# A change to a kernel

A Trainium2 kernel in raw Bass. Each change is traced through the code before it is run; then its result is given, and at the end why.

## The kernel

This version passes the check below. Parts that the changes do not touch are left out, as marked.

~~~python
import concourse.bass as bass
from concourse import mybir
from contextlib import ExitStack
def early_fusion_kernel(nc: bass.Bass, patches, txt, convT, conv_bias, cls, pos, inT, dw_w, dw_b, xpT, dtT, dt_b,
                        a_logs, d_skip, outT, router_w, router_b, w1, w2, w3, out):
    f32, bf16, u32, i32 = mybir.dt.float32, mybir.dt.bfloat16, mybir.dt.uint32, mybir.dt.int32
    ALU, ACT, AX = mybir.AluOpType, mybir.ActivationFunctionType, mybir.AxisListType
    B = patches.shape[0]
    KC = patches.shape[2]
    NPOS = patches.shape[3]
    NTXT = txt.shape[1]
    D = txt.shape[2]
    DH = D // 2
    L = NPOS + NTXT
    J = outT.shape[1]
    NS = a_logs.shape[2]
    RANK = (dtT.shape[0] - 64) if dtT.shape[0] > 64 else dtT.shape[0]
    E = router_w.shape[2]
    HID = w1.shape[3]
    HC = HID // 128
    T = B * L
    EPS = 1e-5
    ROWS = [(NPOS + 1) // 2, NPOS // 2, NTXT]
    OFF = [0, ROWS[0], NPOS]
    R0 = ROWS[0]
    NT = (T + 127) // 128
    NX = (NT * 128 - E) // 128 + E
# ... lines 28 to 35 stand in the diff
            return top.enter_context(nc.semaphore(name))
        def sb(stack, name, shape, dt=f32):
            return stack.enter_context(nc.sbuf_tensor(name, shape, dt))
# ... lines 39 to 45 stand in the diff
        emb_bias = sb(s1, "emb_bias", [R0, 2, D])
        xt = [sb(s1, f"xt{p}", [128, KC, NPOS]) for p in range(2)]
        h0 = [sb(s1, f"h0_{p}", [R0, 3, D]) for p in range(2)]
        xn = [sb(s1, f"xn{p}", [R0, 3, D]) for p in range(2)]
        hnT = [sb(s1, f"hnT{p}", [DH, 2, L]) for p in range(2)]
# ... lines 51 to 64 left out
        inT_s = sb(s2, "inT_s", [DH, 2, 2 * J * 128])
        xpT_s = sb(s2, "xpT_s", [128, J, xpT.shape[2]])
        dtT_s = sb(s2, "dtT_s", [dtT.shape[0], J * 128])
        outT_s = sb(s2, "outT_s", [128, J, D])
# ... lines 69 to 77 left out
        hx = [sb(s2, f"hx{p}", [DH, 2, L]) for p in range(2)]
        hres = [sb(s2, f"hres{p}", [R0, 3, D]) for p in range(2)]
# ... lines 80 to 101 left out
        y_ps = ps(ps2, "y_ps", [128, J, 512])
        misc = ps(ps2, "misc", [128, 512])
        s2.close()
        ps2.close()
        s3 = ExitStack()
# ... lines 107 to 119 stand in the diff
        best = sb(s3, "best", [128, NT])
        prob = sb(s3, "prob", [128, NT])
        onehot = sb(s3, "onehot", [128, NT, E])
        tri = sb(s3, "tri", [128, 128])
        ones = sb(s3, "ones", [128, 128])
        rank_e = sb(s3, "rank_e", [128, NT, E])
        cnt = sb(s3, "cnt", [128, E, NT])
        cum = sb(s3, "cum", [128, E, NT + 1])
        tot_i = sb(s3, "tot_i", [128, E], i32)
        pad_f = sb(s3, "pad_f", [128, E])
        ends = sb(s3, "ends", [128, E + 1])
        prio = sb(s3, "prio", [128, E])
        slot_f = sb(s3, "slot_f", [128, NT])
        slot_u = sb(s3, "slot_u", [128, NT], u32)
# ... lines 134 to 140 stand in the diff
        actT = [sb(s3, f"actT{p}", [128, HC, 128]) for p in range(2)]
        ys = [sb(s3, f"ys{p}", [128, D], bf16) for p in range(2)]
        yr = sb(s3, "yr", [128, NT, D], bf16)
        s3.close()
        ps3 = ExitStack()
        tr3 = ps(ps3, "tr3", [128, 2, 512])
# ... lines 147 to 150 left out
        TB = 512 // E
        NB = (NT + TB - 1) // TB
        lg_ps = up_ps[:, 0, :, :]
# ... lines 154 to 158 left out
        gp_set = sem("gp_set")
# ... lines 160 to 196 left out
        hcg_full = sem("hcg_full")
        hcg_free = sem("hcg_free")
        skip_ok = sem("skip_ok")
        gated = sem("gated")
# ... lines 201 to 207 stand in the diff
        sqrt2 = sem("sqrt2")
        xn2_ok = sem("xn2_ok")
        tr2_ok = sem("tr2_ok")
        x2T_ok = sem("x2T_ok")
        lg_ok = sem("lg_ok")
# ... lines 213 to 216 left out
        xs_in = [sem(f"xs_in{p}") for p in range(2)]
        xsT_ps = sem("xsT_ps")
        xsT_ok = sem("xsT_ok")
        up_ok = sem("up_ok")
        g1_ok = sem("g1_ok")
        act_ok = sem("act_ok")
        actT_ps = sem("actT_ps")
        actT_ok = sem("actT_ok")
        dn_ok = sem("dn_ok")
# ... lines 226 to 237 stand in the diff
        ROUTE_LT = NB + 3
        ROUTE_HOT = NB + 5
        ROUTE_ALL = ROUTE_HOT + 2 + 2 * NB + 1 + E + 3 + 2 + 5 + E + 1
        block = top.enter_context(nc.Block())
# ... lines 242 to 251 left out
        def use_count(i, n):
# ... lines 253 to 259 left out
            if isinstance(i, int) and i == B:
                return NF + len(USES) * (B - 1) + n
            return NF + len(USES) * i - NO + n
        def uses_at(i, unit, place):
            found = []
            for n, (a, b, kind, j, k) in enumerate(USES):
                if (a, b) == (unit, place) and not (is_first(i) if kind == "o" else is_last(i)):
                    found.append((n, kind, j, k))
# ... lines 268 to 274 left out
        def t_of(t, n):
            return not isinstance(t, int) or 0 <= t < n
        def t_in(t):
            return t_of(t, NX)
        def in_pairs(eng, n, step):
            for t in range(2):
                step(t, t)
            with eng.Fori(1, n // 2) as g:
                for p in range(2):
                    step(2 * g + p, p)
            if n % 2:
                step(n - 1, 0)
# ... lines 287 to 296 left out
        def _(sp):
# ... lines 298 to 317 left out
            with sp.Fori(0, B // 2 - 1) as g:
# ... lines 319 to 327 left out
            for p in range(2):
                sp.wait_ge(hn_out[p], 16 * (B // 2))
                sp.wait_ge(h0_out[p], 16 * (B // 2))
            for dst, src in ((inT_s, inT), (xpT_s, xpT), (dtT_s, dtT), (outT_s, outT), (dww, dw_w), (dwb, dw_b),
# ... lines 332 to 342 stand in the diff
                sp.dma_start(hres[p][:, :, :].rearrange("r t d -> r (t d)"), h0_d[i]).then_inc(hres_in[p], 16)
            def store_h1(i, p, count):
                sp.wait_ge(misc_free, count)
                for t in range(3):
                    sp.dma_start(h1_d[bass.ds(L * i + OFF[t], ROWS[t])], hres[p][0:ROWS[t], t, :])\
                      .then_inc(h1_out[p], 16)
            def body(i, p, g):
                if not is_last(i):
                    if not is_first(i):
                        first = isinstance(i, int) and i == 1
                        sp.wait_ge(misc_full, use_count(None if first else i - 2, Z_LAST) + 1)
                    load_hx(i + 1, 1 - p)
                if not (isinstance(i, int) and i < 2):
# ... lines 356 to 363 left out
            if B > 4:
                with sp.Fori(1, B // 2 - 1) as g:
# ... lines 366 to 369 left out
            for p in range(2):
                sp.wait_ge(h1_out[p], 48 * (B // 2))
            sp.wait_ge(misc_free, use_count(B, NO))
            sp.wait_ge(zero_out, 32 if PADDED else 16)
# ... lines 374 to 382 stand in the diff
            def load_xs(t, p):
                sp.dma_start(xs[p][:, :], sorted_x[bass.ds(128 * t, 128)]).then_inc(xs_in[p], 16)
# ... lines 385 to 393 stand in the diff
                    next_xs(2 * g + p, p)
            if NX % 2:
# ... lines 396 to 413 stand in the diff
                             pattern=[[-1, 128]], channel_multiplier=1).then_inc(gp_set, 1)
            gp.wait_ge(hnT_ok, B)
            gp.wait_ge(xn_ok, B)
            for p in range(2):
                gp.wait_ge(hn_out[p], 16 * (B // 2))
                gp.wait_ge(h0_out[p], 16 * (B // 2))
            gp.memset(sel[:, :, :], 0.0).then_inc(gp_set, 1)
            for part in range(3):
                gp.wait_ge(gp_set, 3 + part)
                gp.affine_select(out=sel[:, :, :], in_=sel[:, :, :], compare_op=ALU.not_equal, fill=1.0,
                                 base=-32 * part, pattern=[[-1, 2 * NS], [0, 128]], channel_multiplier=1)\
                  .then_inc(gp_set, 1)
            for buf in (dA[0], dA[1], h_s):
                gp.memset(buf[:, :, :, 0:1], 0.0).then_inc(pads, 1)
            def split_bc(i, k, p):
                base = 4 * (2 * (0 if i is None else i + 1) + k)
# ... lines 430 to 433 left out
                gp.tensor_tensor(rest1[64:96, :], bcf[64:96, k, :], lo, ALU.subtract).then_inc(split, 1)
                gp.tensor_tensor(mid[64:96, :], bcf[64:96, k, :], lo, ALU.subtract).then_inc(split, 1)
                gp.tensor_tensor(hi, bcf[32:64, k, :], hi, ALU.subtract).then_inc(split, 1)
                gp.wait_ge(split, base + 2)
                gp.tensor_tensor(lo, rest1[64:96, :], mid[64:96, :], ALU.subtract).then_inc(split, 1)
                gp.wait_ge(split, base + 4)
            def delta_du(i, k, p):
# ... lines 441 to 443 left out
                gp.tensor_tensor(delta[:, k, :, :], relx[:, :, :], absx[:, :, :], ALU.add).then_inc(delta_ok, 1)
# ... lines 445 to 449 left out
                gp.tensor_tensor(du[p][:, k, :, :], delta[:, k, :, :], u_s[:, :, :], ALU.mult).then_inc(du_ok, 1)
            def times_b(i, unit, p):
# ... lines 452 to 454 left out
                for j in range(J):
                    if not (isinstance(U, int) and U == 0):
                        gp.wait_ge(hcg_full, J * (U - 1) + j + 1)
                    gp.tensor_tensor(h_s[:, j, 0:2, 1:L + 1], gb[:, :, :],
                                     du[p][:, k, j:j + 1, :].to_broadcast([128, 2, L]), ALU.mult).then_inc(dbu_g, 1)
# ... lines 460 to 487 left out
            if B > 2:
                with gp.Fori(0, B // 2 - 1) as g:
# ... lines 490 to 492 left out
            gp.wait_ge(h1_in[0], 16)
            gp.memset(ones[:, :], 1.0).then_inc(gp_set, 1)
            gp.wait_ge(gp_set, 7)
            gp.affine_select(out=tri[:, :], in_=ones[:, :], compare_op=ALU.is_gt, fill=0.0, base=0,
                             pattern=[[1, 128]], channel_multiplier=-1).then_inc(gp_set, 1)
            gp.iota(start_f[:, :], pattern=[[128, NX]], base=0, channel_multiplier=0,
# ... lines 499 to 517 stand in the diff
                act.wait_ge(st_chain, 11 * i + 10)
                act.activation(rt[p][:, :], sd[p][:, 4, :], ACT.Sqrt).then_inc(sqrt_ok, 1)
                act.wait_ge(tr_ok, i + 1)
                if not (isinstance(i, int) and i < 2):
                    act.wait_ge(hn_out[p], 16 * g)
                act.activation(hnT[p][:, :, :], tr_ps[0:DH, p, :, 0:L], ACT.Copy).then_inc(hnT_ok, 1)
            ln1(0, 0, 0)
            ln1(1, 1, 0)
            with act.Fori(1, B // 2) as g:
# ... lines 527 to 531 left out
            def take(i, n, kind, j, k, p):
# ... lines 533 to 535 left out
                if kind == "x":
# ... lines 537 to 541 left out
                elif kind == "o":
                    act.activation(hres[p][0:ROWS[j], j, :], misc[0:ROWS[j], 0:D], ACT.Copy).then_inc(misc_free, 1)
                elif kind == "z":
# ... lines 545 to 547 left out
                elif kind == "dt":
# ... lines 549 to 602 left out
            def body(i, p):
                for unit in range(4):
# ... lines 605 to 610 left out
                    for place in "abcde":
                        for n, kind, j, k in uses_at(i, unit, place):
                            take(i, n, kind, j, k, 1 - p)
# ... lines 614 to 622 left out
            for n, kind, j, k in front_uses():
                if kind == "dt":
                    silu(0, None)
                take(None, n, kind, j, k, 0)
# ... lines 627 to 630 left out
            if B > 2:
                with act.Fori(0, B // 2 - 1) as g:
                    body(2 * g + 1, 1)
                    body(2 * g + 2, 0)
            body(B - 1, 1)
            for t in range(NO):
# ... lines 637 to 649 stand in the diff
                act.wait_ge(xsT_ps, t + 1)
                if not (isinstance(t, int) and t < 2):
                    act.wait_ge(up_ok, t - 1)
                act.activation(xsT[p][:, :, :], tr3[0:DH, p, 0:256].rearrange("p (a b) -> p a b", a=2),
                               ACT.Copy).then_inc(xsT_ok, 1)
            def expert(t, p, g):
                if t_in(t):
                    act.wait_ge(up_ok, t + 1)
                    if not (isinstance(t, int) and t < 2):
                        act.wait_ge(act_ok, t - 1)
                    act.activation(g1[p][:, :], up_ps[:, p, 0, :], ACT.Silu).then_inc(g1_ok, 1)
                if t_in(t + 2):
                    xsT_copy(t + 2, p)
                if t_in(t - 1):
                    act.wait_ge(actT_ps, t)
                    if not (isinstance(t, int) and t < 3):
# ... lines 666 to 672 left out
        def _(pe):
            def embed(i, p, g):
                pe.wait_ge(xt_in[p], 16 * g + 16)
                if not (isinstance(i, int) and i < 2):
                    pe.wait_ge(h0_ok, i - 1)
                for t in range(2):
                    for c in range(KC):
                        mm = pe.matmul(emb_ps[0:ROWS[t], p, t, 0:D], xt[p][:, c, OFF[t]:OFF[t] + ROWS[t]],
                                       convT_s[:, c, :], start=(c == 0), stop=(c == KC - 1))
                mm.then_inc(emb_mm, 1)
            def transpose1(i, p):
# ... lines 684 to 686 left out
                for t in range(3):
                    for h in range(2):
                        mm = pe.transpose(tr_ps[0:DH, p, h, OFF[t]:OFF[t] + ROWS[t]],
                                          xn[p][0:ROWS[t], t, DH * h:DH * h + DH], ident[0:ROWS[t], 0:ROWS[t]])
                mm.then_inc(tr_ok, 1)
            pe.wait_ge(w1_in, 16 * W1_DMAS)
            pe.wait_ge(gp_set, 2)
# ... lines 694 to 705 left out
            def put(i, n, kind, j, k, p, g):
# ... lines 707 to 710 left out
                if kind == "x" or kind == "z":
# ... lines 712 to 714 left out
                    for h in range(2):
                        mm = pe.matmul(misc[:, 0:L], inT_s[:, h, c0:c0 + 128], hx[p][:, h, :],
                                       start=(h == 0), stop=(h == 1))
                elif kind == "dt" or kind == "bc":
# ... lines 719 to 723 left out
                    for jj in range(J):
                        mm = pe.matmul(misc[0:m, 0:L], xpT_s[:, jj, c0:c0 + m], u_s[:, jj, :],
                                       start=(jj == 0), stop=(jj == J - 1))
                elif kind == "p":
                    r = slice(64 * k, 64 * k + RANK)
                    mm = pe.matmul(misc[:, 0:L], dtT_s[r, 128 * j:128 * j + 128], dt_in[r, :], start=True, stop=True)
                elif kind == "o":
# ... lines 731 to 733 left out
                    for jj in range(J):
                        mm = pe.matmul(misc[0:ROWS[j], 0:D], yg[:, jj, OFF[j]:OFF[j] + ROWS[j]], outT_s[:, jj, :],
                                       start=(jj == 0), stop=False)
                    mm = pe.matmul(misc[0:ROWS[j], 0:D], ident[0:ROWS[j], 0:ROWS[j]], hres[p][0:ROWS[j], j, :],
                                   start=False, stop=True)
                mm.then_inc(misc_full, 1)
            def broadcast(slot, p, unit, c, pair, done):
                k, half = unit // 2, unit % 2
                for m in range(2):
                    n = c * NS + half * HN + 2 * pair + m
                    mm = pe.matmul(bc_ps[:, slot, m, 0:L], sel[:, n, :], bcs[p][:, k, :], start=True, stop=True)
                mm.then_inc(done, 1)
            def add(i, unit, n):
# ... lines 747 to 752 left out
                for m in range(2):
                    x = hc[:, (ND * unit + r) % RING, m, :] if who == "d" else hcg[:, r, m, :]
                    mm = pe.matmul(y_ps[:, r % J, 0:L], ident[:, :], x, start=False,
                                   stop=unit == 3 and who == "d" and r >= ND - J and m == 1)
                mm.then_inc(hc_free if who == "d" else hcg_free, 1)
# ... lines 758 to 761 left out
            def skip(i):
                if not is_first(i):
                    pe.wait_ge(gated, 3 * i)
                for j in range(J):
                    mm = pe.matmul(y_ps[:, j, 0:L], diag_d[:, j, :], u_s[:, j, :], start=True, stop=False)
                mm.then_inc(skip_ok, 1)
# ... lines 768 to 772 left out
            def body(i, p, g):
                for unit in range(4):
# ... lines 775 to 814 left out
                    for n in range(2):
                        add(i, unit, n)
                    pe.wait_ge(hc_full, ND * U + J)
                    broadcast(1, p, unit, 1, 3, bc_full)
                    add(i, unit, 2)
            pe.wait_ge(w2_in, 16 * W2_DMAS)
            pe.wait_ge(set2, 3 + J)
            pe.wait_ge(gp_set, 6)
            pe.wait_ge(hnT_ok, B)
            for n, kind, j, k in front_uses():
                put(None, n, kind, j, k, 0, 0)
# ... lines 826 to 828 left out
            if B > 2:
                with pe.Fori(0, B // 2 - 1) as g:
                    body(2 * g + 1, 1, g)
                    body(2 * g + 2, 0, g + 1)
            body(B - 1, 1, B // 2 - 1)
            add_before(B, 0, 3, 12)
# ... lines 835 to 859 stand in the diff
            for ops, out_ps in ((tri, [lg_ps[:, n, :] for n in range(2)]), (ones, [b[:, :] for b in cnt_ps])):
                for n in range(NB):
                    a, b = 512 * n, min(512 * n + 512, NT * E)
                    mm = pe.matmul(out_ps[n][:, 0:b - a], ops[:, :], oh[:, a:b], start=True, stop=True)
            mm.then_inc(rank_ok, 1)
            pe.wait_ge(route, ROUTE_ALL)
            def expert_of(t):
                return pe.value_load(texp_i[0:1, bass.ds(t, 1)], min_val=0, max_val=E - 1)
            def transpose_x(t, p, g):
                pe.wait_ge(xs_in[p], 16 * g + 16)
                if not (isinstance(t, int) and t < 2):
                    pe.wait_ge(xsT_ok, t - 1)
                for h in range(2):
                    mm = pe.transpose(tr3[0:DH, p, 128 * h:128 * h + 128], xs[p][:, DH * h:DH * h + DH], ident[:, :])
                mm.then_inc(xsT_ps, 1)
            def expert(t, p, g):
                if t_in(t):
                    e = expert_of(t)
                    pe.wait_ge(xsT_ok, t + 1)
                    if not (isinstance(t, int) and t < 2):
                        pe.wait_ge(act_ok, t - 1)
                    for n, w in enumerate((w1_s, w2_s)):
                        for h in range(2):
                            mm = pe.matmul(up_ps[:, p, n, :], xsT[p][:, h, :],
                                           w[:, h, bass.ds(e, 1), :].rearrange("p o h -> p (o h)"),
                                           start=(h == 0), stop=(h == 1))
                    mm.then_inc(up_ok, 1)
                if t_in(t + 2):
                    transpose_x(t + 2, p, g + 1)
                if t_in(t - 1):
# ... lines 890 to 892 left out
                    for c in range(HC):
                        mm = pe.transpose(at_ps[:, 128 * c:128 * c + 128], act_s[1 - p][:, 128 * c:128 * c + 128],
                                          ident[:, :])
                    mm.then_inc(actT_ps, 1)
                if t_in(t - 2):
# ... lines 898 to 901 left out
                    for c in range(HC):
                        mm = pe.matmul(dn_ps[:, 0:D], actT[p][:, c, :],
                                       w3_s[:, c, bass.ds(e, 1), :].rearrange("p o h -> p (o h)"),
                                       start=(c == 0), stop=(c == HC - 1))
                    mm.then_inc(dn_ok, 1)
# ... lines 907 to 911 left out
        def _(dve):
# ... lines 913 to 920 left out
            def embed(i, p, g):
# ... lines 922 to 930 left out
                for t in range(3):
                    dve.bn_stats(bst[p][:, t, :], h0[p][:, t, :]).then_inc(st_chain, 1)
# ... lines 933 to 935 left out
                dve.tensor_tensor(total, me, mo, ALU.add).then_inc(st_chain, 1)
                dve.tensor_tensor(diff, me, mo, ALU.subtract).then_inc(st_chain, 1)
                dve.tensor_tensor(sq, se, so, ALU.add).then_inc(st_chain, 1)
                dve.wait_ge(st_chain, 11 * i + 6)
                dve.tensor_scalar(mean, total, 0.5, None, ALU.mult).then_inc(st_chain, 1)
                dve.tensor_tensor(diff, diff, diff, ALU.mult).then_inc(st_chain, 1)
                dve.tensor_scalar(var, sq, 1.0 / D, EPS, ALU.mult, ALU.add).then_inc(st_chain, 1)
                dve.wait_ge(st_chain, 11 * i + 9)
                dve.scalar_tensor_tensor(var, diff, 0.25, var, ALU.mult, ALU.add).then_inc(st_chain, 1)
# ... lines 945 to 961 left out
            dve.tensor_scalar(a_neg[:, :, :], a_neg[:, :, :], -1.0, None, ALU.mult).then_inc(set2, 1)
            dve.tensor_tensor(dsum[:, :], dsk[:, 0:J], dsk[:, J:2 * J], ALU.add).then_inc(set2, 1)
            dve.wait_ge(set2, 3)
            dve.wait_ge(gp_set, 2)
            for j in range(J):
                dve.tensor_scalar(diag_d[:, j, :], ident[:, :], dsum[:, j:j + 1], None, ALU.mult).then_inc(set2, 1)
            dve.wait_ge(pads, 3)
            def conv(i):
                nxt = 0 if i is None else i + 1
                for j in range(J):
                    dve.wait_ge(misc_free, use_count(i, j) + 1)
                    dve.scalar_tensor_tensor(xc[:, j, 1:L], xraw[:, j, 0:L - 1], dww[:, j, 0:1], xc[:, j, 1:L],
                                             ALU.mult, ALU.add).then_inc(xc_left, 1)
                for j in range(J):
                    dve.wait_ge(xc_left, J * nxt + j + 1)
                    dve.scalar_tensor_tensor(xc[:, j, 0:L - 1], xraw[:, j, 1:L], dww[:, j, 2:3], xc[:, j, 0:L - 1],
                                             ALU.mult, ALU.add).then_inc(xc_ok, 1)
            def gate(i, p):
# ... lines 980 to 983 left out
                for j in range(J):
                    dve.tensor_tensor(yg[:, j, :], y_ps[:, j, 0:L], z_s[p][:, j, :], ALU.mult).then_inc(gated, 1)
            def body(i, p):
                for unit in range(4):
# ... lines 988 to 1000 left out
                    for j in range(J):
# ... lines 1002 to 1008 left out
                        dve.tensor_tensor_scan(b, a, b, 0.0, ALU.mult, ALU.add).then_inc(scan_ok, 1)
                        if unit == 0 and j == 1 and not is_first(i):
                            gate(i - 1, 1 - p)
                    for q in range(1, DP + 1):
                        dve.wait_ge(bc_full, 2 * DP * U + DP + q)
                        for j in range(J):
# ... lines 1015 to 1018 left out
                            if not (isinstance(n, int) and n <= 0):
                                dve.wait_ge(hc_free, n)
                            dve.tensor_tensor(hc[:, (ND * unit + r) % RING, :, :],
                                              h_s[:, j, 2 * q:2 * q + 2, 1:L + 1], bc_ps[:, q % 2, :, 0:L], ALU.mult)\
# ... lines 1023 to 1025 left out
            if B > 2:
                with dve.Fori(0, B // 2 - 1) as g:
                    body(2 * g + 1, 1)
                    body(2 * g + 2, 0)
            body(B - 1, 1)
# ... lines 1031 to 1039 stand in the diff
                ln2_count[0] += 1
                dve.wait_ge(ln2, ln2_count[0])
            dve.wait_ge(ln2, NT)
            me, se, mo, so = (bst2[:, :, c] for c in (1, 2, 4, 5))
            ln_step(dve.tensor_tensor(stat[:, 0, :], me, mo, ALU.add))
            ln_step(dve.tensor_tensor(stat[:, 1, :], me, mo, ALU.subtract))
            ln_step(dve.tensor_tensor(stat[:, 2, :], se, so, ALU.add))
            ln_step(dve.tensor_scalar(stat[:, 3, :], stat[:, 0, :], 0.5, None, ALU.mult))
            ln_step(dve.tensor_tensor(stat[:, 1, :], stat[:, 1, :], stat[:, 1, :], ALU.mult))
            ln_step(dve.tensor_scalar(stat[:, 4, :], stat[:, 2, :], 1.0 / D, EPS, ALU.mult, ALU.add))
            ln_step(dve.scalar_tensor_tensor(stat[:, 4, :], stat[:, 1, :], 0.25, stat[:, 4, :], ALU.mult, ALU.add))
# ... lines 1051 to 1060 stand in the diff
                done[0] += 1
# ... lines 1062 to 1068 stand in the diff
                step(dve.tensor_tensor(lg[:, a:b, :], lg_ps[:, n, 0:E * (b - a)].rearrange("p (t e) -> p t e", e=E),
                                       rb_s[:, :].unsqueeze(1).to_broadcast([128, b - a, E]), ALU.add))
            step(dve.tensor_reduce(lmax[:, :], lg[:, :, :], AX.X, ALU.max))
            step(dve.tensor_tensor(lt[:, :, :], lg[:, :, :], over_e(lmax[:, :]), ALU.subtract))
            dve.wait_ge(gp_set, 10)
            step(dve.scalar_tensor_tensor(onehot[:, :, :], lt[:, :, :], 0.0,
                                          prio[:, :].unsqueeze(1).to_broadcast([128, NT, E]), ALU.is_equal, ALU.mult))
# ... lines 1076 to 1080 left out
            step(dve.tensor_reduce(lmax[:, :], lt[:, :, :], AX.X, ALU.add))
            step(dve.reciprocal(prob[:, :], lmax[:, :]))
            dve.wait_ge(rank_ok, 1)
            for n in range(NB):
                a, b = TB * n, min(TB * n + TB, NT)
                step(dve.tensor_copy(rank_e[:, a:b, :], lg_ps[:, n, 0:E * (b - a)].rearrange("p (t e) -> p t e", e=E)))
                step(dve.tensor_copy(cnt[:, :, a:b],
                                     cnt_ps[n][:, 0:E * (b - a)].rearrange("p (t e) -> p e t", e=E)))
            step(dve.memset(cum[:, :, 0:1], 0.0))
            for e in range(E):
                step(dve.tensor_tensor_scan(cum[:, e, 1:NT + 1], ones[:, 0:NT], cnt[:, e, :], 0.0, ALU.mult, ALU.add))
            step(dve.tensor_scalar(tot_i[:, :], cum[:, :, NT], 127.0, None, ALU.add))
# ... lines 1093 to 1095 left out
            step(dve.tensor_tensor_scan(ends[:, 1:E + 1], ones[:, 0:E], pad_f[:, :], 0.0, ALU.mult, ALU.add))
            step(dve.tensor_tensor(rank_e[:, :, :], rank_e[:, :, :], cum[:, :, 0:NT].rearrange("p e t -> p t e"), ALU.add))
            step(dve.tensor_tensor(rank_e[:, :, :], rank_e[:, :, :],
                                   ends[:, 0:E].unsqueeze(1).to_broadcast([128, NT, E]), ALU.add))
            step(dve.tensor_tensor(rank_e[:, :, :], rank_e[:, :, :], onehot[:, :, :], ALU.mult))
            step(dve.tensor_reduce(slot_f[:, :], rank_e[:, :, :], AX.X, ALU.add))
            step(dve.tensor_copy(slot_u[:, :], slot_f[:, :]))
            step(dve.memset(texp[:, :], 0.0))
            for e in range(1, E):
                step(dve.scalar_tensor_tensor(texp[:, :], start_f[:, :], ends[0:1, e:e + 1], texp[:, :],
                                              ALU.is_ge, ALU.add))
# ... lines 1107 to 1129 stand in the diff
           L0_attn_conv_b, L0_attn_x_proj_w, L0_attn_dt_proj_w, L0_attn_dt_proj_b, L0_attn_A_logs, L0_attn_Ds,
           L0_attn_out_proj_w, L0_ffn_router_w, L0_ffn_router_b, L0_ffn_w1, L0_ffn_w2, L0_ffn_w3):
    import numpy as np
    import concourse.bacc as bacc
    from concourse.bass_utils import run_bass_kernel_spmd
    B, C, H, W = x.shape
    D, _, P, _ = L0_tok_conv_w.shape
    n = H // P
    DH, J = D // 2, L0_attn_out_proj_w.shape[1] // 128
    R = L0_attn_dt_proj_w.shape[2]
    S = L0_attn_A_logs.shape[1]
    E, _, HID = L0_ffn_w1.shape
# ... lines 1142 to 1147 left out
    xpT = np.concatenate(rows).T.reshape(J, 128, -1).transpose(1, 0, 2)
    dtw = np.asarray(L0_attn_dt_proj_w)
    dtT = np.concatenate([dtw[0].T, np.zeros((64 - R, J * 128), f), dtw[1].T])
    def by_block(a, *rest):
        return np.asarray(a).reshape(-1, 128, *rest).transpose(1, 0, *range(2, 2 + len(rest)))
    arrays = {
        "patches": patches,
        "txt": np.asarray(txt),
        "convT": np.asarray(L0_tok_conv_w).reshape(D, -1, 128).transpose(2, 1, 0),
        "conv_bias": np.broadcast_to(np.asarray(L0_tok_conv_b), (128, D)),
        "cls": np.asarray(L0_tok_cls_token)[0],
        "pos": np.asarray(L0_tok_pos_emb)[0],
        "inT": np.asarray(L0_attn_in_proj_w).T.reshape(2, DH, -1).transpose(1, 0, 2),
# ... lines 1161 to 1180 left out
    L = n * n + 1 + txt.shape[1]
# ... lines 1182 to 1185 left out
~~~

## The check

Each version is built for the chip and then run in the instruction-level simulator with its race detector on. The run must end, and the outputs must be finite and agree with the reference within bounds. A version can fail by a data race, a semaphore race, a deadlock, NaN or inf, wrong values, a read of memory that it has not written, or a refusal by the build. The simulator fills memory that was never written with NaN and refuses most reads of bytes that still belong to an earlier tile.

## Change 1, to the kernel above

~~~diff
--- before.py
+++ after.py
@@ -28,8 +28,8 @@
     hn_d = nc.dram_tensor("ln1_T", (B, DH, 2 * L), f32, kind="Internal").ap()
     h0_d = nc.dram_tensor("h0", (B, R0, 3 * D), f32, kind="Internal").ap()
     h1_d = nc.dram_tensor("h1", (NT * 128, D), f32, kind="Internal").ap()
-    sorted_x = nc.dram_tensor("sorted_x", (NX * 128, D), f32, kind="Internal").ap()
-    sorted_y = nc.dram_tensor("sorted_y", (NX * 128, D), bf16, kind="Internal").ap()
+    sorted_x = nc.dram_tensor("sorted_x", (NX * 128, D + 1), f32, kind="Internal").ap()
+    token_y = nc.dram_tensor("token_y", (NT * 128 + 128, D), bf16, kind="Internal").ap()
     top = ExitStack()
     with top:
         def sem(name):
@@ -39,7 +39,7 @@
         def ps(stack, name, shape):
             return stack.enter_context(nc.psum_tensor(name, shape, f32))
         ident = sb(top, "ident", [128, 128])
-        zero_s = sb(top, "zero_s", [128, D])
+        zero_s = sb(top, "zero_s", [128, D + 1])
         s1 = ExitStack()
         convT_s = sb(s1, "convT_s", [128, KC, D])
         posb = sb(s1, "posb", [R0, 2, D])
@@ -107,13 +107,13 @@
         w1_s = sb(s3, "w1_s", [DH, 2, E, HID])
         w2_s = sb(s3, "w2_s", [DH, 2, E, HID])
         w3_s = sb(s3, "w3_s", [128, HC, E, D])
-        xn2 = sb(s3, "xn2", [128, NT, D])
+        xn2 = sb(s3, "xn2", [128, NT, D + 1])
         bst2 = sb(s3, "bst2", [128, NT, 6])
         stat = sb(s3, "stat", [128, 6, NT])
         root = sb(s3, "root", [128, NT])
         rw_s = sb(s3, "rw_s", [DH, 2, E])
         rb_s = sb(s3, "rb_s", [128, E])
-        x2T = [sb(s3, f"x2T{p}", [DH, 2, 128]) for p in range(2)]
+        x2T = [sb(s3, f"x2T{p}", [DH, 2, 2, 128]) for p in range(2)]
         lg = sb(s3, "lg", [128, NT, E])
         lt = sb(s3, "lt", [128, NT, E])
         lmax = sb(s3, "lmax", [128, NT])
@@ -134,7 +134,9 @@
         start_f = sb(s3, "start_f", [1, NX])
         texp = sb(s3, "texp", [1, NX])
         texp_i = sb(s3, "texp_i", [1, NX], i32)
-        xs = [sb(s3, f"xs{p}", [128, D]) for p in range(2)]
+        xs = [sb(s3, f"xs{p}", [128, D + 1]) for p in range(2)]
+        hold = [sb(s3, f"hold{p}", [128, 1]) for p in range(2)]
+        tok_u = [sb(s3, f"tok_u{p}", [128, 1], u32) for p in range(2)]
         xsT = [sb(s3, f"xsT{p}", [DH, 2, 128]) for p in range(2)]
         g1 = [sb(s3, f"g1_{p}", [128, HID]) for p in range(2)]
         act_s = [sb(s3, f"act_s{p}", [128, HID]) for p in range(2)]
@@ -201,7 +203,10 @@
         h1_out = [sem(f"h1_out{p}") for p in range(2)]
         zero_ok = sem("zero_ok")
         zero_out = sem("zero_out")
-        H1_PARTS = [(0, NT // 4), (NT // 4, NT // 2), (NT // 2, NT)]
+        ROLL = next(r for r in (3, 2, 1) if NT % r == 0)
+        parts = [0, NT // ROLL // 4, NT // ROLL // 2, NT // ROLL]
+        H1_PARTS = [(a * ROLL, b * ROLL) for a, b in zip(parts, parts[1:])]
+        NM = (NT + 1) // 2
         h1_in = [sem(f"h1_in{n}") for n in range(len(H1_PARTS))]
         wr_in = sem("wr_in")
         ln2 = sem("ln2")
@@ -226,12 +231,15 @@
         ys_ok = sem("ys_ok")
         ys_out = [sem(f"ys_out{p}") for p in range(2)]
         h1_back = sem("h1_back")
-        yr_in = sem("yr_in")
+        hold_ok = sem("hold_ok")
+        tok_ok = sem("tok_ok")
+        y_parts = range(0, NT, 8 * ROLL)
+        yr_in = [sem(f"yr_in{n}") for n in range(len(y_parts))]
         fin_ok = sem("fin_ok")
         fin_out = sem("fin_out")
         LN2_VAR = NT + 7
         PADDED = NT * 128 > T
-        GROUP = 8
+        GROUP = 4 * ROLL
         W1_DMAS = 6
         W2_DMAS = 9
         W3_DMAS = 3
@@ -332,11 +340,11 @@
                              (dtb, dt_b), (alog, a_logs), (dsk, d_skip)):
                 d = dst[tuple(slice(None) for _ in dst.shape)]
                 sp.dma_start(d, src).then_inc(w2_in, 16)
-            sp.wait_ge(zero_ok, 1)
+            sp.wait_ge(zero_ok, 2)
             sp.dma_start(sorted_x.rearrange("(t p) d -> p t d", p=128),
-                         zero_s[:, :].unsqueeze(1).to_broadcast([128, NX, D])).then_inc(zero_out, 16)
+                         zero_s[:, :].unsqueeze(1).to_broadcast([128, NX, D + 1])).then_inc(zero_out, 16)
             if PADDED:
-                sp.dma_start(h1_d[T:NT * 128], zero_s[0:NT * 128 - T, :]).then_inc(zero_out, 16)
+                sp.dma_start(h1_d[T:NT * 128], zero_s[0:NT * 128 - T, 0:D]).then_inc(zero_out, 16)
             def load_hx(i, p):
                 sp.dma_start(hx[p][:, :, :].rearrange("r t d -> r (t d)"), hn_d[i]).then_inc(hx_in[p], 16)
             def load_res(i, p):
@@ -374,9 +382,9 @@
             for dst, src in ((rw_s, router_w), (rb_s, router_b)):
                 d = dst[tuple(slice(None) for _ in dst.shape)]
                 sp.dma_start(d, src).then_inc(wr_in, 16)
-            h1_v = h1_d.rearrange("(t p) d -> p t d", p=128)
+            h1_v = h1_d.rearrange("(p t) d -> p t d", p=128)
             for n, (a, b) in enumerate(H1_PARTS):
-                sp.dma_start(xn2[:, a:b, :], h1_v[:, a:b, :]).then_inc(h1_in[n], 16)
+                sp.dma_start(xn2[:, a:b, 0:D], h1_v[:, a:b, :]).then_inc(h1_in[n], 16)
             for dst, src in ((w1_s, w1), (w2_s, w2), (w3_s, w3)):
                 d = dst[tuple(slice(None) for _ in dst.shape)]
                 sp.dma_start(d, src).then_inc(w3_in, 16)
@@ -385,9 +393,10 @@
             sp.wait_ge(scat, 16 * NT)
             load_xs(0, 0)
             load_xs(1, 1)
-            sp.dma_start(xn2[:, :, :], h1_v).then_inc(h1_back, 16)
+            sp.dma_start(xn2[:, :, 0:D], h1_v).then_inc(h1_back, 16)
             def next_xs(t, p):
                 sp.wait_ge(xsT_ps, t - 1)
+                sp.wait_ge(hold_ok, t - 1)
                 load_xs(t, p)
             with sp.Fori(1, NX // 2) as g:
                 for p in range(2):
@@ -396,18 +405,28 @@
                 next_xs(NX - 1, 0)
             for p in range(2):
                 sp.wait_ge(ys_out[p], 16 * ((NX + 1 - p) // 2))
+            ty_v = token_y[0:NT * 128].rearrange("(p t) d -> p t d", p=128)
+            for n, a in enumerate(y_parts):
+                b = min(a + 8 * ROLL, NT)
+                sp.dma_start(yr[:, a:b, :], ty_v[:, a:b, :]).then_inc(yr_in[n], 16)
+            full = T // NT
+            stores = 0
             for a in range(0, NT, GROUP):
-                b = min(a + GROUP, T // 128)
-                sp.wait_ge(fin_ok, min(a + GROUP, NT))
-                if b > a:
-                    sp.dma_start(out[128 * a:128 * b].rearrange("(t p) d -> p t d", p=128), xn2[:, a:b, :])\
-                      .then_inc(fin_out, 16)
-            if T % 128:
-                sp.dma_start(out[T - T % 128:T], xn2[0:T % 128, NT - 1, :]).then_inc(fin_out, 16)
-            sp.wait_ge(fin_out, 16 * (len([a for a in range(0, NT, GROUP) if T // 128 > a]) + (T % 128 > 0)))
+                b = min(a + GROUP, NT)
+                sp.wait_ge(fin_ok, b)
+                sp.dma_start(out[0:full * NT].rearrange("(p t) d -> p t d", t=NT)[:, a:b, :],
+                             xn2[0:full, a:b, 0:D]).then_inc(fin_out, 16)
+                stores += 1
+                c = min(b, T % NT)
+                if c > a:
+                    sp.dma_start(out[full * NT + a:full * NT + c], xn2[full:full + 1, a:c, 0:D]).then_inc(fin_out, 16)
+                    stores += 1
+            sp.wait_ge(fin_out, 16 * stores)
         @block.gpsimd
         def _(gp):
-            gp.memset(zero_s[:, :], 0.0).then_inc(zero_ok, 1)
+            gp.memset(zero_s[:, 0:D], 0.0).then_inc(zero_ok, 1)
+            gp.iota(zero_s[:, D:D + 1], pattern=[[1, 1]], base=NT * 128, channel_multiplier=1,
+                    allow_small_or_imprecise_dtypes=True).then_inc(zero_ok, 1)
             gp.memset(ident[:, :], 0.0).then_inc(gp_set, 1)
             gp.wait_ge(gp_set, 1)
             gp.affine_select(out=ident[:, :], in_=ident[:, :], compare_op=ALU.not_equal, fill=1.0, base=0,
@@ -499,19 +518,18 @@
                     allow_small_or_imprecise_dtypes=True).then_inc(gp_set, 1)
             gp.iota(prio[:, :], pattern=[[-1, E]], base=E, channel_multiplier=0,
                     allow_small_or_imprecise_dtypes=True).then_inc(gp_set, 1)
+            gp.iota(xn2[:, :, D:D + 1], pattern=[[1, NT], [1, 1]], base=0, channel_multiplier=NT,
+                    allow_small_or_imprecise_dtypes=True).then_inc(gp_set, 1)
+            gp.wait_ge(gp_set, 11)
             gp.wait_ge(route, ROUTE_ALL)
             for t in range(NT):
                 gp.indirect_dma_start(sorted_x, bass.IndirectOffsetOnAxis(ap=slot_u[:, t:t + 1], axis=0),
                                       xn2[:, t, :], None).then_inc(scat, 16)
             def store_ys(t, p):
                 gp.wait_ge(ys_ok, t + 1)
-                gp.dma_start(sorted_y[bass.ds(128 * t, 128)], ys[p][:, :]).then_inc(ys_out[p], 16)
+                gp.indirect_dma_start(token_y, bass.IndirectOffsetOnAxis(ap=tok_u[p][:, 0:1], axis=0),
+                                      ys[p][:, :], None).then_inc(ys_out[p], 16)
             in_pairs(gp, NX, store_ys)
-            for p in range(2):
-                gp.wait_ge(ys_out[p], 16 * ((NX + 1 - p) // 2))
-            for t in range(NT):
-                gp.indirect_dma_start(yr[:, t, :], None, sorted_y,
-                                      bass.IndirectOffsetOnAxis(ap=slot_u[:, t:t + 1], axis=0)).then_inc(yr_in, 16)
         @block.scalar
         def _(act):
             def ln1(i, p, g):
@@ -637,13 +655,15 @@
                 take(B, t, "o", t, 0, 1)
             act.wait_ge(ln2, LN2_VAR)
             act.activation(root[:, :], stat[:, 4, :], ACT.Sqrt).then_inc(sqrt2, 1)
-            def x2T_copy(t, p):
-                act.wait_ge(tr2_ok, t + 1)
-                if not (isinstance(t, int) and t < 2):
-                    act.wait_ge(lg_ok, t - 1)
-                act.activation(x2T[p][:, :, :], tr3[0:DH, p, 0:256].rearrange("p (a b) -> p a b", a=2),
+            def x2T_copy(m, p):
+                act.wait_ge(tr2_ok, m + 1)
+                if not (isinstance(m, int) and m < 2):
+                    act.wait_ge(lg_ok, m - 1)
+                n = NT - 2 * m if isinstance(m, int) and 2 * m + 2 > NT else 2
+                act.activation(x2T[p][:, 0:n, :, :],
+                               tr3[0:DH, p, 0:256 * n].rearrange("p (t a b) -> p t a b", a=2, b=128),
                                ACT.Copy).then_inc(x2T_ok, 1)
-            in_pairs(act, NT, x2T_copy)
+            in_pairs(act, NM, x2T_copy)
             act.wait_ge(route, ROUTE_LT)
             act.activation(lt[:, :, :], lt[:, :, :], ACT.Exp).then_inc(rexp, 1)
             def xsT_copy(t, p):
@@ -835,25 +855,26 @@
             for t in range(NO):
                 put(B, t, "o", t, 0, 1, B // 2 - 1)
             pe.wait_ge(wr_in, 32)
-            def tile2(t, p):
-                if t_of(t, NT):
-                    pe.wait_ge(xn2_ok, t + 1)
-                    if not (isinstance(t, int) and t < 2):
-                        pe.wait_ge(x2T_ok, t - 1)
-                    for h in range(2):
-                        mm = pe.transpose(tr3[0:DH, p, 128 * h:128 * h + 128],
-                                          xn2[:, bass.ds(t, 1), DH * h:DH * h + DH].rearrange("p o d -> p (o d)"),
-                                          ident[:, :])
+            def pair2(m, p):
+                if m < NM:
+                    pe.wait_ge(xn2_ok, min(2 * m + 2, NT))
+                    if m >= 2:
+                        pe.wait_ge(x2T_ok, m - 1)
+                    for t in range(2 * m, min(2 * m + 2, NT)):
+                        for h in range(2):
+                            c = 256 * (t % 2) + 128 * h
+                            mm = pe.transpose(tr3[0:DH, p, c:c + 128], xn2[:, t, DH * h:DH * h + DH], ident[:, :])
                     mm.then_inc(tr2_ok, 1)
-                if t_of(t - 1, NT):
-                    pe.wait_ge(x2T_ok, t)
-                    b, c = (t - 1) // TB, (t - 1) % TB
-                    for h in range(2):
-                        mm = pe.matmul(lg_ps[:, b, E * c:E * c + E], x2T[1 - p][:, h, :], rw_s[:, h, :],
-                                       start=(h == 0), stop=(h == 1), skip_group_check=True)
+                if m > 0:
+                    pe.wait_ge(x2T_ok, m)
+                    for t in range(2 * m - 2, min(2 * m, NT)):
+                        b, c = t // TB, t % TB
+                        for h in range(2):
+                            mm = pe.matmul(lg_ps[:, b, E * c:E * c + E], x2T[1 - p][:, t % 2, h, :], rw_s[:, h, :],
+                                           start=(h == 0), stop=(h == 1), skip_group_check=True)
                     mm.then_inc(lg_ok, 1)
-            for t in range(NT + 1):
-                tile2(t, t % 2)
+            for m in range(NM + 1):
+                pair2(m, m % 2)
             pe.wait_ge(route, ROUTE_HOT)
             pe.wait_ge(gp_set, 10)
             oh = onehot[:, :, :].rearrange("p t e -> p (t e)")
@@ -1031,9 +1052,11 @@
             gate(B - 1, 1)
             for n, (a, b) in enumerate(H1_PARTS):
                 dve.wait_ge(h1_in[n], 16)
-                with dve.Fori(a, b) as t:
-                    dve.bn_stats(bst2[:, bass.ds(t, 1), :].rearrange("p o s -> p (o s)"),
-                                 xn2[:, bass.ds(t, 1), :].rearrange("p o d -> p (o d)")).then_inc(ln2, 1)
+                with dve.Fori(a // ROLL, b // ROLL) as g:
+                    for r in range(ROLL):
+                        t = ROLL * g + r
+                        dve.bn_stats(bst2[:, bass.ds(t, 1), :].rearrange("p o s -> p (o s)"),
+                                     xn2[:, bass.ds(t, 1), 0:D].rearrange("p o d -> p (o d)")).then_inc(ln2, 1)
             ln2_count = [NT]
             def ln_step(ins):
                 ins.then_inc(ln2, 1)
@@ -1051,10 +1074,12 @@
             assert ln2_count[0] == LN2_VAR
             dve.wait_ge(sqrt2, 1)
             ln_step(dve.reciprocal(stat[:, 5, :], root[:, :]))
-            with dve.Fori(0, NT) as t:
-                x = xn2[:, bass.ds(t, 1), :].rearrange("p o d -> p (o d)")
-                dve.tensor_scalar(x, x, stat[:, 3, bass.ds(t, 1)], stat[:, 5, bass.ds(t, 1)], ALU.subtract, ALU.mult)\
-                   .then_inc(xn2_ok, 1)
+            with dve.Fori(0, NT // ROLL) as g:
+                for r in range(ROLL):
+                    t = ROLL * g + r
+                    x = xn2[:, bass.ds(t, 1), 0:D].rearrange("p o d -> p (o d)")
+                    dve.tensor_scalar(x, x, stat[:, 3, bass.ds(t, 1)], stat[:, 5, bass.ds(t, 1)],
+                                      ALU.subtract, ALU.mult).then_inc(xn2_ok, 1)
             done = [0]
             def step(ins):
                 ins.then_inc(route, 1)
@@ -1062,7 +1087,7 @@
                 dve.wait_ge(route, done[0])
             def over_e(x, n=NT):
                 return x.unsqueeze(2).to_broadcast([128, n, E])
-            dve.wait_ge(lg_ok, NT)
+            dve.wait_ge(lg_ok, NM)
             dve.wait_ge(wr_in, 32)
             for n in range(NB):
                 a, b = TB * n, min(TB * n + TB, NT)
@@ -1107,23 +1132,33 @@
             step(dve.tensor_copy(texp_i[:, :], texp[:, :]))
             assert done[0] == ROUTE_ALL, (done[0], ROUTE_ALL)
             def expert(t, p, g):
+                if t_in(t - 2):
+                    if not (isinstance(t, int) and t < 4):
+                        dve.wait_ge(ys_out[p], 16 * (g - 1))
+                    dve.wait_ge(hold_ok, t - 1)
+                    dve.tensor_copy(tok_u[p][:, :], hold[p][:, :]).then_inc(tok_ok, 1)
+                    dve.wait_ge(tok_ok, t - 1)
                 if t_in(t):
+                    dve.wait_ge(xs_in[p], 16 * g + 16)
+                    dve.tensor_copy(hold[p][:, :], xs[p][:, D:D + 1]).then_inc(hold_ok, 1)
                     dve.wait_ge(g1_ok, t + 1)
                     if not (isinstance(t, int) and t < 2):
                         dve.wait_ge(actT_ps, t - 1)
                     dve.tensor_tensor(act_s[p][:, :], g1[p][:, :], up_ps[:, p, 1, :], ALU.mult).then_inc(act_ok, 1)
                 if t_in(t - 2):
                     dve.wait_ge(dn_ok, t - 1)
-                    if not (isinstance(t, int) and t < 4):
-                        dve.wait_ge(ys_out[p], 16 * (g - 1))
                     dve.tensor_copy(ys[p][:, :], dn_ps[:, 0:D]).then_inc(ys_ok, 1)
             expert_schedule(dve, expert)
             dve.wait_ge(h1_back, 16)
-            dve.wait_ge(yr_in, 16 * NT)
-            with dve.Fori(0, NT) as t:
-                x = xn2[:, bass.ds(t, 1), :].rearrange("p o d -> p (o d)")
-                dve.scalar_tensor_tensor(x, yr[:, bass.ds(t, 1), :].rearrange("p o d -> p (o d)"),
-                                         prob[:, bass.ds(t, 1)], x, ALU.mult, ALU.add).then_inc(fin_ok, 1)
+            for n, a in enumerate(y_parts):
+                b = min(a + 8 * ROLL, NT)
+                dve.wait_ge(yr_in[n], 16)
+                with dve.Fori(a // ROLL, b // ROLL) as g:
+                    for r in range(ROLL):
+                        t = ROLL * g + r
+                        x = xn2[:, bass.ds(t, 1), 0:D].rearrange("p o d -> p (o d)")
+                        dve.scalar_tensor_tensor(x, yr[:, bass.ds(t, 1), :].rearrange("p o d -> p (o d)"),
+                                                 prob[:, bass.ds(t, 1)], x, ALU.mult, ALU.add).then_inc(fin_ok, 1)
 _INS = ["patches", "txt", "convT", "conv_bias", "cls", "pos", "inT", "dw_w", "dw_b", "xpT", "dtT", "dt_b", "a_logs",
         "d_skip", "outT", "router_w", "router_b", "w1", "w2", "w3"]
 def kernel(x, txt, L0_tok_conv_w, L0_tok_conv_b, L0_tok_cls_token, L0_tok_pos_emb, L0_attn_in_proj_w, L0_attn_conv_w,
~~~

### Trace

**Step 1. The hunks in order.**
- DRAM: `sorted_x` rows widen to `D + 1`; `sorted_y` is replaced by `token_y` with `NT * 128 + 128` rows.
- SBUF: `zero_s`, `xn2` and `xs` gain a column, `x2T` gains a pair dimension, and `hold` and `tok_u` are new.
- Constants: `ROLL`, `H1_PARTS`, `NM`, `GROUP`, `y_parts`. Semaphores: `hold_ok`, `tok_ok`, and `yr_in` as a list.
- SP: the zero fill waits for 2; `h1_v` becomes `(p t)`; `next_xs` also waits for `hold_ok`; `yr` loads and output stores are rewritten.
- GpSimd: two iotas are added, the result store becomes a scatter, and the gathers are removed.
- ACT and PE: router transposes and logits go in pairs.
- DVE: LN2, normalisation and final add are unrolled by `ROLL`; the expert step copies the index column.

**Step 2. Token numbering.** With `"(p t) d -> p t d"`, `xn2[p, t]` holds token p·NT + t. The iota over `xn2[:, :, D:D + 1]`, with `pattern=[[1, NT], [1, 1]]` and `channel_multiplier=NT`, writes p·NT + t. The numbers agree. Ranks may follow any token order, since each token's own slot is used. `prob[p, t]`, `yr[p, t]` and the reloaded `xn2[p, t]` share the layout, `ty_v` being `(p t)` too. fp32 holds these small integers exactly.

**Step 3. The index column's writer and reader.** Does the scatter read column D before it is written? The increments of `gp_set` count 2 for ident, 4 for sel (3 to 6), ones 7, tri 8, start_f 9, prio 10, and the new iota 11. `gp.wait_ge(gp_set, 11)` stands before the scatters. Waits for 10 elsewhere keep their meaning, as the new increment follows prio's in the same queue. The iota overlays older SBUF only after `gp.wait_ge(h1_in[0], 16)`, and SP issues that load after its waits on `h1_out` and the last `misc_free`. The loads and the normalisation write `0:D`, which are other bytes.

**Step 4. Zero fill.** `gp.memset(zero_s[:, 0:D], 0.0)` and the iota each raise `zero_ok`; SP waits for 2. Every unused slot s gets index NT·128 + s % 128. The largest is NT·128 + 127, inside `token_y`. Within one tile of 128 slots those indices differ, so no single scatter repeats a row.

**Step 5. Hold and token index.** First trips: t = 0 and 1 copy `hold[0]` and `hold[1]` after `xs_in[p]` reaches 16. At t = 2, p = 0: `hold_ok >= 1` (tile 0), `tok_u[0]` is copied, `tok_ok >= 1` is waited for, and then tile 2 overwrites `hold[0]`. That wait closes the WAR. At t = 6, g = 3, p = 0: `ys_out[0] >= 32` means the stores of tiles 0 and 2 are done, and `tok_u[0]` is rewritten for tile 4. That is the right count. `ys[0]` is written later in the same step, so the earlier wait covers it as well. GpSimd reads `tok_u[p]` after `ys_ok >= t + 1`, raised behind the waited-for `tok_ok`. At the tail, t = NX + 1 copies tile NX − 1 and no new hold follows.

**Step 6. Can the new waits close a cycle?** SP's load of t needs `hold_ok >= t - 1`, the hold of tile t − 2, at the start of DVE `expert(t - 2)`. PE's `expert(t - 2)` issues the up matmuls first and only then transposes tile t. DVE reaches that hold after finishing `expert(t - 3)`, whose `g1_ok` comes from ACT's `expert(t - 3)`, behind the `up_ok` of PE's `expert(t - 3)`, and whose `dn_ok` comes from PE's `expert(t - 3)`. No instruction waits on its own successor. The lines of `expert_schedule` are left out.

**Step 7. Overwriting xs.** `load_xs(t, p)` follows `xsT_ps >= t - 1` and `hold_ok >= t - 1`; both readers of tile t − 2 are finished. The removed gathers' waits are replaced by SP's retained `ys_out` waits before the `yr` loads. Every one of the NT·128 tokens has a slot, so each row read from `token_y` was written.

**Step 8. Two scatters into the spare rows.** Can tiles t and t + 1 write one row of `token_y`? Real tokens cannot, as each occurs once. Padding at the same partition of two tiles can: both name NT·128 + p. NX is NT − 1 + E for E up to 128, so wholly padded tiles can sit side by side at the end. `ys_out` holds back only tile t + 2, so two such scatters may be in flight. The Trainium skill says that DMAs through one engine are not ordered in their writes, so this overlap is real. Both write the result of a zero row, which is zero (silu(0)·0), and no printed line reads those rows. The values are safe; whether the detector resolves data-dependent rows and reports it cannot be seen here. The NT scatters into `sorted_x` are also unordered, but on disjoint rows, so they do not settle it.

**Step 9. Router pairs.** Pair m puts four 128-column transposes in `tr3[:, p]`, 512 fp32, which is one bank. The skill's PSUM page allows four packed transposes, as nothing accumulates. PE rewrites half p after `x2T_ok >= m - 1`; ACT rewrites `x2T[p]` after `lg_ok >= m - 1`, the matmuls of pair m − 2. Counts for `tr2_ok`, `x2T_ok` and `lg_ok` are each NM, and DVE waits for NM. With odd NT, could the last copy, taken symbolically when NM is even, read 512 columns where 256 are new? For NT = 11, m = 5 reads the old half from pair 3, which was written, and the second half of `x2T` is unused. Harmless.

**Step 10. Unrolled loops.** NT is a multiple of ROLL, and part bounds are too; g from a // ROLL to b // ROLL with r covers a to b. `LN2_VAR` and the `fin_ok` count are unchanged. An empty first part would need NT // ROLL < 4; NT is not shown.

**Step 11. Output.** Tokens below `full * NT` come from whole partitions; the rest from partition `full`, columns below T % NT. The sets are disjoint and cover T. SP waits for `fin_ok >= b` before each store and counts `stores`. Where T % NT is not zero, the source `xn2[full:full + 1, a:c, 0:D]` has a leading dimension of one against a 2-D destination. The element order is the same; the Trainium skill does not say whether the builder minds.

**Step 12. Space.** `x2T` grows 2 KiB per partition in all and `xn2` by 4·NT bytes; the total cannot be formed.

**Step 13. Weighing.** Nothing found gives wrong values or a stuck wait. The riskiest new access is the scatter into `token_y`: its live rows are unique, its index is closed by `dve.wait_ge(tok_ok, t - 1)` ahead of `ys_ok`, and its readers by SP's `ys_out` waits. The unordered writes to spare rows are the main doubt (B), and the leading dimension of the remainder store a lesser one (H). The forecast is a pass, with moderate confidence.

Verdict before the run: it passes the check (chance of passing: 60 in 100).

### Result

The version failed with a data race.

~~~text
RaceCondition: Single-core race (core 0)
WRITE(token_y) without proper synchronization with prior op WRITE(token_y) that updates ys_out1 to 592, but this WRITE only waited on ys_out1 >= 576. Both are SDMA packets (numbered per (queue, engine) ring, over the whole run, in the order their producers registered them): prior is packet #142 on SWDGE queue 0 (qPoolDynamic) engine 0; current is packet #143 on SWDGE queue 0 (qPoolDynamic) engine 0: same ring (engine 0), but no packet from #142 up to (not including) #143 carries DMB or WB, and a bit on the later packet itself orders nothing before it. Remedy: DMB or WB on the earlier packet (o [cut]
Prior Instruction I-1272 :  PL DMACopy out=[dt.bfloat16@token_y_set:[[192, 8960], [1, 192]]] in=[dt.bfloat16@ys1_set:[[192, 128], [1, 192]], dt.uint32@tok_u1_set:[[1, 128], [1, 1]], R[Pool_last_index_1270]] queue=qPoolDynamic mode=Copy oob_is_err=True cce_op=AluOpType.bypass single_packet=False ant_dge_precooked=False  update:S[ys_out1]+=16
Current Instruction I-1266 :  PL DMACopy out=[dt.bfloat16@token_y_set:[[192, 8960], [1, 192]]] in=[dt.bfloat16@ys0_set:[[192, 128], [1, 192]], dt.uint32@tok_u0_set:[[1, 128], [1, 1]], R[Pool_last_index_1264]] queue=qPoolDynamic mode=Copy oob_is_err=True cce_op=AluOpType.bypass single_packet=False ant_dge_precooked=False  update:S[ys_out0]+=16
~~~

## Trying a fix

Step 8 found this fault: ys_out1 reaching 592 is the store of tile 73, and tile 74's scatter had ys_out1 only at 576, tile 71. Both write spare rows of token_y. store_ys must wait for the previous tile's scatter to finish.

~~~diff
--- before.py
+++ after.py
@@ -528,4 +528,6 @@
             def store_ys(t, p):
                 gp.wait_ge(ys_ok, t + 1)
+                if not (isinstance(t, int) and t == 0):
+                    gp.wait_ge(ys_out[1 - p], 8 * (t + p))
                 gp.indirect_dma_start(token_y, bass.IndirectOffsetOnAxis(ap=tok_u[p][:, 0:1], axis=0),
                                       ys[p][:, :], None).then_inc(ys_out[p], 16)
~~~

For t = 2g the wait asks ys_out[1] for 16g, for t = 2g + 1 it asks ys_out[0] for 16(g + 1): in both cases every store through tile t - 1. Tile 74 then asks for 592. Earlier scatters raise those counts without needing later ones, so no cycle arises, and no space is added. The remaining risk is a second fault in the remainder store or the yr loads, which this race hid. Chance of passing: 88 in 100.

The patched version passed the check.

The pass confirms that waiting for the preceding tile's scatter clears the reported race; no second fault showed. The patch is a real ordering and cures the fault, at the price that two result scatters are never in flight together. Dummy indices that differ between neighbouring tiles would be another way to mend it. That needs more than another fill of `zero_s[:, D:D + 1]`, since that one column is broadcast to all NX tiles, and `token_y` would need more spare rows; no run tested that. The patched version was not run on a chip.

## Why change 1 failed

The rule comes from the message: on one ring a packet does not order a later write behind its own write, unless it carries DMB or WB. The message names no rows; that the shared ones are spare rows follows from the code, in which each token has one slot. Before the change, `sorted_y[bass.ds(128 * t, 128)]` gave every store its own block, so stores in flight needed no order.

By the code a chip would lose nothing here: token rows are unique, both padding writes are zero, and `ty_v` stops at `NT * 128`.

The trace in hindsight. Step 8 found the very pair: "Padding at the same partition of two tiles can: both name NT·128 + p", with "two such scatters may be in flight". It then let the harmless values weigh for a pass and left open whether the checker resolves rows. Step 13 kept it as a doubt and forecast a pass, at 60 in 100.

What was assumed is that unread spare rows might escape a race check. The check fails a version for a data race, and the message reports two writes that nothing orders, without a word on their values or on a later reader. The code showed all that was needed: `base=NT * 128, channel_multiplier=1`, broadcast over the NX tiles, gives unused slots at the same partition of any two tiles the same index, and the only waits on `ys_out[p]` were DVE's for the same parity and SP's at the end.

Step 13's lesser doubt, the remainder store with a leading dimension of one, is untouched by the patched version, which passed; the run does not show whether such a store is issued.

To carry over. When block stores become indirect scatters with dummy indices for padding, check whether two scatters in flight can name one dummy row; equal or unread values do not order two DMA writes, and a race check may report them.
